# Convolution block with residual, then top-two mixture-of-experts feed-forward over tokens

A Trainium2 kernel in raw Bass, and a series of changes to it. Each change is traced through the code, then its result is given.

Eight chunks of 512 tokens pass through normalisation, a convolution with residual, and a router that picks two experts per token; PE, ACT, DVE and Pool each run their own in-order stream of calls. Expert weights are centred on PE into the `ps_c` banks and split by ACT and DVE into a head and a tail in `wall3`. Pool scatters each token row to `zsa` at its first expert's slot, and SP loads rows back through the eight-slot ring `zt`. A loop over 38 units of two tiles applies the experts: 19 units for each token's first expert, whose partial rows are scattered to `zsb`, then 19 for the second, scattered to `out`. Semaphore counts alone order the engines, and PSUM banks are handed from one phase to the next under those counts.

## The inputs

The reference program's inputs, by name, type and shape:

~~~text
x: float32 [16, 16, 16, 128]
L0_conv_kernel: float32 [3, 3, 16, 128]
L0_conv_bias: float32 [128]
L0_ffn_router_w: float32 [8, 128]
L0_ffn_w_gate: float32 [8, 128, 256]
L0_ffn_w_up: float32 [8, 128, 256]
L0_ffn_w_down: float32 [8, 256, 128]
~~~

## The kernel

This version passes the check below. Parts that the changes do not touch are left out, as marked.

~~~python
from contextlib import ExitStack
import numpy as np
import concourse.bass as bass
from concourse import mybir
ALU = mybir.AluOpType
ACT = mybir.ActivationFunctionType
AX = mybir.AxisListType
F32 = mybir.dt.float32
F32R = mybir.dt.float32r
BF16 = mybir.dt.bfloat16
U32 = mybir.dt.uint32
I32 = mybir.dt.int32
P = 128
IMG, HH, WW = 2, 16, 16
PAIRS = HH // 2
N = IMG * HH * WW
TT = N // P
CHUNKS = 8
TOK = CHUNKS * N
E = 8
H = 256
GROUPS = 8
GC = P // GROUPS
CH = 2
HC = P // CH
HG = GROUPS // CH
BANDS = 2 * 3
EPS_CONV, EPS_FFN = 1e-6, 1e-5
BATCHES = [(n, n + 1) for n in range(CHUNKS)]
LAST = len(BATCHES) - 1
EARLY = 4
BATCH_OF = [b for b, (c0, c1) in enumerate(BATCHES) for _ in range(c0, c1)]
BT = TT
CAP = TOK + P
NULL = E * CAP
EARLY_TOK = BATCHES[EARLY][1] * N
T1 = -(-(EARLY_TOK - (E - 1) * (P - 1)) // P)
TILES = (TOK + (E - 1) * (P - 1)) // P
TA = TILES - T1
TILES += (T1 + TA + TILES) % 2
U1, U2, U3 = T1 // 2, (T1 + TA) // 2, (T1 + TA + TILES) // 2
UNITS = U3
TABLE_UNIT = U1 - 3
X_GROUPS = [(0, 1), (1, 2), (2, 4), (4, 6), (6, 8)]
META = P
RSTD, WA, WB, SLOT_A, SLOT_B, TOKEN = (META + i for i in range(6))
ROW_A = META + 6
ACC = ROW_A
ROW_B = ROW_A + P
WROW = 2 * 2 * H + 2 * P
RING = 8
NOWHERE = 1 << 20
ROUND = 12582912.0
def metaformer_moe(nc, x_rows, x_pairs, conv_k, conv_b, router, gate_up_w, down_w, out):
    zsa = nc.dram_tensor("zsa", [NULL + P, ROW_A], F32, kind="Internal").ap()
    zsb = nc.dram_tensor("zsb", [NULL + P, ROW_B], F32, kind="Internal").ap()
    with ExitStack() as ctx:
        def sb(name, shape, dt=F32):
            return ctx.enter_context(nc.sbuf_tensor(name, shape, dt))
        def sem(name):
            return ctx.enter_context(nc.semaphore(name))
# ... lines 62 to 104 left out
        row_off = sb("row_off", [P, 2])
        free = sb("free", [P, 1])
        ceil_a, rem = sb("ceil_a", [P, 2, E]), sb("rem", [P, 2, E])
        tri2 = sb("tri2", [P, 2, E, E])
        ends2, skip2 = sb("ends2", [P, 2, E]), sb("skip2", [P, 2, E])
        by2 = sb("by2", [P, 5, E])
        sum2, row2, entry2 = sb("sum2", [P, 5]), sb("row2", [P, 2]), sb("entry2", [P, 5])
        tab1, tab2 = sb("tab1", [1, 2 * T1], I32), sb("tab2", [1, 5 * TILES], I32)
        base_i = sb("base_i", [1, 2 * E], I32)
        zt = sb("zt", [P, RING, 2, ROW_B])
        z_hi = [sb(f"z_hi{b}", [P, 2, P], F32R) for b in range(2)]
        z_lo = [sb(f"z_lo{b}", [P, 2, P], F32R) for b in range(2)]
        sg = [sb(f"sg{b}", [P, 2, H]) for b in range(2)]
        hh = [sb(f"hh{b}", [P, 2, H]) for b in range(2)]
        hT = [sb(f"hT{b}", [P, 2, H]) for b in range(2)]
        def bank(name, cols=N):
            return ctx.enter_context(nc.psum_tensor(name, [P, cols], F32))
# ... lines 122 to 181 left out
        def through_ring(u):
            return 32 * (u // RING + 1)
        @block.sync
        def _(sp):
# ... lines 186 to 214 left out
            load_xp(CHUNKS - 1)
            sp.dma_start(wall3[:, :, 4 * H:5 * H].bitcast(F32), down_w).then_inc(down_loaded, 16)
            sp.wait_ge(nulls_ready, 1)
            sp.dma_start(zsa[NULL:NULL + P, :], nulls[:, 0:ROW_A]).then_inc(null_tiles, 16)
            sp.dma_start(zsb[0:P, :], nulls[:]).then_inc(null_tiles, 16)
            def load_units(first, last, src, width, tab, row0, need0=None):
                held = 2 * (last - first)
                _, rows = nc.values_load_multi_w_load_instructions(
                    tab[0:1, row0:row0 + held], engines=[mybir.EngineType.SP], min_val=0, max_val=NULL,
                    skip_runtime_bounds_check_because="the table's rows are clamped to the null tile on the chip")
                for u in range(first, last):
                    if need0 is not None:
                        at = need0 + 2 * (u - first) + 1
                        need = sp.value_load(tab[0:1, at:at + 1], min_val=T1, max_val=T1 + TA)
                        sp.wait_ge(landed, need)
                    if u >= RING:
                        sp.wait_ge(stored[u % RING], through_ring(u - RING))
                    for s in range(2):
                        sp.dma_start(zt[:, u % RING, s, 0:width], src[bass.ds(rows[2 * (u - first) + s], P), :]
                                     ).then_inc(zt_loaded[u % RING], 16)
            def load_set(lo, hi, src, width, tab, row0, need0=None):
                for first, last in [(lo, lo + 1)] + [(f, min(f + 3, hi)) for f in range(lo + 1, hi, 3)]:
                    i = 2 * (first - lo)
                    load_units(first, last, src, width, tab, row0 + i,
                               None if need0 is None else need0 + i)
            for n in range(BATCHES[EARLY][1]):
                sp.wait_ge(scattered[n], 16 * TT)
            sp.wait_ge(table_ready, 1)
            load_set(0, U1, zsa, ROW_A, tab1, T1)
            sp.wait_ge(regions_ready, 1)
            _, ends_at = nc.values_load_multi_w_load_instructions(
                base_i[0:1, :], engines=[mybir.EngineType.SP], min_val=0, max_val=NULL,
                skip_runtime_bounds_check_because="a region's count is at most all the tokens")
            for e in range(E - 1):
                sp.dma_start(zsa[bass.ds(ends_at[e], P), :], nulls[:, 0:ROW_A]).then_inc(a_padded, 16)
            for n in range(BATCHES[EARLY][1], CHUNKS):
                sp.wait_ge(scattered[n], 16 * TT)
            sp.wait_ge(null_tiles, 32)
            sp.wait_ge(a_padded, 16 * (E - 1))
            sp.wait_ge(table_ready, 2)
            load_set(U1, U2 - 3, zsa, ROW_A, tab2, 2 * TILES)
            for e in range(1, E):
                sp.dma_start(zsb[bass.ds(ends_at[E + e], P), :], nulls[:]).then_inc(b_padded, 16)
            load_set(U2 - 3, U2, zsa, ROW_A, tab2, 2 * TILES + 2 * (U2 - 3 - U1))
            sp.wait_ge(b_padded, 16 * (E - 1))
            load_set(U2, U3, zsb, ROW_B, tab2, 3 * TILES, 4 * TILES)
            for u in range(UNITS - RING, UNITS):
                sp.wait_ge(stored[u % RING], through_ring(u))
        @block.tensor
        def _(pe):
            def keep_warm(bank, times):
                for _ in range(times):
                    nc.tensor.matmul(bank[:, 0:P], ident[:], ident[:], start=True, stop=True)
            def centre_router():
                pe.wait_ge(cmat2_ready, 1)
                pe.wait_ge(rw_loaded, 16)
                for h in range(CH):
                    last = nc.tensor.matmul(ps_rw[:, h * E:(h + 1) * E], cmat2[:, h].rearrange("p k c -> p (k c)"), rwt[:],
                                            start=True, stop=True)
                last.then_inc(rwc_ready, 1)
            def centre(e):
                pe.wait_ge(ew_loaded[e], 16)
                if e > 3:
                    pe.wait_ge(w_lo_ready, e - 3)
                nc.tensor.matmul(ps_c[e], cmat[:], ew[:, e], start=True, stop=True).then_inc(centred, 1)
            def transpose_x(n):
                pe.wait_ge(xn_ready, n + 1)
# ... lines 282 to 303 left out
            def rows_and_logits(n):
                b = BATCH_OF[n]
                pe.wait_ge(t_ready, CH * n + 2)
                if n >= 2:
                    pe.wait_ge(t_copied, n - 1)
                else:
                    pe.wait_ge(w_lo_ready, n + 5)
                rows = ps_t[n % 2].rearrange("p (b k h c) -> p b k h c", b=IMG, k=2, h=CH)
                for i in range(IMG):
                    for h in range(CH):
                        last = nc.tensor.transpose(rows[:, i, :, h, :], xp[:, n, h, i * P:(i + 1) * P], ident[:])
                last.then_inc(t_rows_ready, 1)
                if n == 0:
                    pe.wait_ge(rwp_ready, 2)
                if n == BATCHES[b][0]:
                    if b < 2:
                        pe.wait_ge(w_lo_ready, 7 + b)
                    else:
                        pe.wait_ge(slots_ready, b - 1)
                at = (n - BATCHES[b][0]) * TT * E
                for i in range(IMG):
                    lo = at + i * 2 * E
                    for h in range(CH):
                        last = nc.tensor.matmul(ps_route[b][:, lo:lo + 2 * E], xp[:, n, h, i * P:(i + 1) * P],
                                                rwp[:, h].rearrange("p k e -> p (k e)"), start=h == 0, stop=h == CH - 1)
                last.then_inc(logits_ready, 1)
            def rank(b):
                held = (BATCHES[b][1] - BATCHES[b][0]) * TT
                pe.wait_ge(mask_ready, b + 1)
                dst = ranks_of(b)
                nc.tensor.matmul(dst, upper[:], mask[:, BT - held:BT + 1, :], start=True, stop=False)
                for t in range(held):
                    last = nc.tensor.matmul(dst[:, t + 1:held + 1, :], ones[:],
                                            mask[:, BT - held + t:BT - held + t + 1, :].broadcast_to([P, held - t, 2 * E]),
                                            start=False, stop=t == held - 1)
                last.then_inc(rank_ready, 1)
            def table(i, entry, cols, tiles):
                pe.wait_ge(entry_ready, i + 1)
                for c in range(cols):
                    last = nc.tensor.matmul(ps_table[0:1, c * tiles:(c + 1) * tiles],
                                            entry[0:tiles, c:c + 1], ident[0:tiles, 0:tiles], start=True, stop=True)
                last.then_inc(table_ps_ready, 1)
            def expert_of(u, i):
                tab, lo = (tab1, 2 * u) if u < U1 else (tab2, 2 * (u - U1) if u < U2 else TILES + 2 * (u - U2))
                _, at = nc.values_load_multi_w_load_instructions(
                    tab[0:1, lo + i:lo + i + 1], engines=[mybir.EngineType.PE], min_val=0, max_val=(E - 1) * WROW,
                    skip_runtime_bounds_check_because="the table's experts are clamped to the last one on the chip")
                return at[0]
            def transpose_z(u):
                pe.wait_ge(zt_loaded[u % RING], through_ring(u))
                if u >= 1:
                    pe.wait_ge(z_hi_ready, u)
                    pe.wait_ge(z_lo_ready, u)
                for s in range(2):
                    last = nc.tensor.transpose(ps_z[:, s * P:(s + 1) * P], zt[:, u % RING, s, 0:P], ident[:])
                last.then_inc(zT_ready, 1)
            def gate_up(u, s, at):
                if s == 0:
                    pe.wait_ge(z_hi_ready, u + 1)
                    if u >= 2:
                        pe.wait_ge(h_ready, u - 1)
                hi, lo = wall[:, bass.ds(at[s], 2 * H)], wall[:, bass.ds(at[s] + 2 * H, 2 * H)]
                dst = ps_gu[u % 2][:, s * N:(s + 1) * N]
                following = []
                nc.tensor.matmul(dst, z_hi[u % 2][:, s, :], hi, start=True, stop=False)
                if s == 1 and u + 1 < UNITS:
                    if u + 1 == U1:
                        pe.wait_ge(table_ready, 2)
                    following.append(expert_of(u + 1, 0))
                nc.tensor.matmul(dst, z_hi[u % 2][:, s, :], lo, start=False, stop=False)
                if s == 1 and u + 1 < UNITS:
                    following.append(expert_of(u + 1, 1))
                if s == 0:
                    pe.wait_ge(z_lo_ready, u + 1)
                nc.tensor.matmul(dst, z_lo[u % 2][:, s, :], hi, start=False, stop=True).then_inc(gu_ready, 1)
                return following
            def transpose_h(u):
# ... lines 381 to 386 left out
                last.then_inc(hps_ready, 1)
            def down(u, at):
                pe.wait_ge(hT_ready, u + 1)
                if u >= 2:
                    pe.wait_ge(y_ready, u - 1)
                for s in range(2):
                    for j in range(2):
                        last = nc.tensor.matmul(ps_y[u % 2][:, s * P:(s + 1) * P], hT[u % 2][:, s, j * P:(j + 1) * P],
                                                wall[:, bass.ds(at[s] + 4 * H + j * P, P)].bitcast(F32),
                                                start=j == 0, stop=j == 1)
                last.then_inc(yps_ready, 1)
            pe.wait_ge(ident_ready, 1)
            keep_warm(ps_y1, 11)
            centre_router()
            centre(0)
            centre(1)
            transpose_x(0)
            centre(2)
            pe.wait_ge(ck_loaded[0], 16)
            pe.wait_ge(rwp_ready, 2)
            for n in range(CHUNKS):
                conv(n, 0)
                if n + 1 < CHUNKS:
# ... lines 410 to 423 left out
                    conv(n, 1, range(0, 2))
                    table(0, entry1, 2, T1)
                    conv(n, 1, range(2, BANDS))
                if n == 0:
                    for e in range(4, E):
                        centre(e)
            keep_warm(ps_y0, 2)
            rows_and_logits(CHUNKS - 1)
            rank(LAST - 1)
            pe.wait_ge(w_lo_ready, E)
            pe.wait_ge(down_loaded, 16)
            pe.wait_ge(table_ready, 1)
            transpose_z(0)
            keep_warm(ps_y0, 2)
            at = {0: [expert_of(0, 0), expert_of(0, 1)]}
            for u in range(UNITS + 2):
                if u < UNITS:
                    if u == 0:
                        pe.wait_ge(t_ready, CH * CHUNKS)
                    if u == 1:
                        pe.wait_ge(t_copied, CHUNKS)
                    gate_up(u, 0, at[u])
                if u == 2:
                    rank(LAST)
                if u == UNITS - 1:
                    gate_up(u, 1, at[u])
                if u >= 2:
                    if u == 3:
                        pe.wait_ge(slots_ready, LAST + 1)
                    down(u - 2, at[u - 2])
                if u + 1 < UNITS:
                    if u == TABLE_UNIT + 1:
                        pe.wait_ge(table_ready, 2)
                    transpose_z(u + 1)
                if 1 <= u <= UNITS:
                    if u == 1:
                        pe.wait_ge(slots_ready, LAST)
                    transpose_h(u - 1)
                if u < UNITS - 1:
                    at[u + 1] = gate_up(u, 1, at[u])
                if u == TABLE_UNIT:
                    pe.wait_ge(z_hi_ready, u + 2)
                    pe.wait_ge(z_lo_ready, u + 2)
                    table(1, entry2, 5, TILES)
        @block.scalar
        def _(act):
            def normalise_x(n):
                group = [i for i, (c0, c1) in enumerate(X_GROUPS) if c0 <= n < c1][0]
                act.wait_ge(rstd1_ready, group + 1)
                if n >= 2:
                    act.wait_ge(xnT_ready, n - 1)
                out4 = xn[n % 2][:].rearrange("p (h b) (k c) -> p h b k c", h=CH, k=2)
                for t in range(TT):
                    i = n * TT + t
                    last = nc.scalar.activation(out4[:, :, t // 2, t % 2, :],
                                                xt[:, i, :].rearrange("p (h c) -> p h c", h=CH),
                                                ACT.Identity, bias=nmr1[:, i:i + 1], scale=rstd1[:, i:i + 1])
                last.then_inc(xn_ready, 1)
# ... lines 482 to 485 left out
            def pad_both(n):
                act.wait_ge(xnT_ready, n + 1)
                if n >= 2:
                    act.wait_ge(conv_ready, CH * (n - 1))
                pads(n, 0, pad_even)
                if n >= 1:
                    pads(n, 1, pad_odd)
            def add_bias(n):
                act.wait_ge(xp_loaded[n], 16)
                for h in range(CH):
                    last = nc.scalar.activation(xp[:, n, h], xp[:, n, h], ACT.Identity, bias=bias[:, h:h + 1])
                last.then_inc(xb_ready, 1)
            def copy_rows(n):
                act.wait_ge(t_rows_ready, n + 1)
                nc.scalar.copy(zr[:, n * TT:(n + 1) * TT, 0:P], ps_t[n % 2].rearrange("p (t c) -> p t c", c=P)
                               ).then_inc(t_copied, 1)
            def weigh(b):
                c0, c1 = BATCHES[b]
                act.wait_ge(gap_ready, b + 1)
                if b >= 1:
                    act.wait_ge(w_ready, b)
                nc.scalar.activation(th[:], gap_n[:], ACT.Tanh).then_inc(th_ready, 1)
                act.wait_ge(rh_ready, b + 1)
                nc.scalar.activation(zr[:, c0 * TT:c1 * TT, RSTD], rh[:, c0 * TT:c1 * TT], ACT.Copy, scale=2.0
                                     ).then_inc(rstd_written, 1)
            def weight_heads(e):
                act.wait_ge(centred, e + 1)
                nc.scalar.copy(wall3[:, e, 0:2 * H], ps_c[e]).then_inc(w_hi_ready, 1)
            def router_blocks():
                act.wait_ge(rwc_ready, 1)
                act.wait_ge(rwp_zeroed, 1)
                for k, (rows, _) in enumerate(parities):
                    nc.scalar.copy(rwp[rows, :, k, :], ps_rw[rows, :].rearrange("p (h e) -> p h e", h=CH)
                                   ).then_inc(rwp_ready, 1)
            def z_heads(u):
                act.wait_ge(zT_ready, u + 1)
                if u >= 2:
                    act.wait_ge(gu_ready, 2 * u - 2)
                nc.scalar.copy(z_hi[u % 2][:].rearrange("p s c -> p (s c)"), ps_z[:, 0:2 * P]).then_inc(z_hi_ready, 1)
            def silu(u, s):
                act.wait_ge(gu_ready, 2 * u + s + 1)
                if u >= 2 and s == 0:
                    act.wait_ge(h_ready, u - 1)
                nc.scalar.activation(sg[u % 2][:, s, :], ps_gu[u % 2][:, s * N:s * N + H], ACT.Silu,
                                     scale=zt[:, u % RING, s, RSTD:RSTD + 1]).then_inc(sg_ready, 1)
            def h_cols(u):
                act.wait_ge(hps_ready, u + 1)
                if u >= 2:
                    act.wait_ge(yps_ready, u - 1)
                nc.scalar.copy(hT[u % 2][:].rearrange("p s c -> p (s c)"), ps_h[:]).then_inc(hT_ready, 1)
            act.dma_start(bias[:], conv_b).then_inc(bias_loaded, 16)
            act.dma_start(rwt[:], router).then_inc(rw_loaded, 16)
            act.wait_ge(neghalf_ready, 1)
            nc.scalar.activation(th[:], neghalf[:, 0:BT], ACT.Silu)
            normalise_x(0)
            router_blocks()
            act.wait_ge(pads_zeroed, 2)
            pad_both(0)
            weight_heads(0)
            weight_heads(1)
            normalise_x(1)
            weight_heads(2)
            act.wait_ge(bias_loaded, 16)
            add_bias(0)
            for n in range(CHUNKS):
                if n >= 2:
                    weigh(n - 2)
                if n + 1 < CHUNKS:
                    pad_both(n + 1)
                if n == 0:
                    weight_heads(3)
                if n >= 1:
                    copy_rows(n - 1)
                if n + 2 < CHUNKS:
                    normalise_x(n + 2)
                if n + 1 < CHUNKS:
                    add_bias(n + 1)
# ... lines 563 to 580 left out
        def _(dve):
            def stats_x(n):
                dve.wait_ge(x_loaded[n], 16)
                for t in range(0, TT, 2):
                    i = n * TT + t
                    last = nc.vector.bn_stats(bn1[:, i:i + 2, :].rearrange("p t k -> p (t k)"),
                                              xt[:, i:i + 2, :].rearrange("p t c -> p c t"))
                last.then_inc(bn1_ready, 1)
            def variance_x(group):
                c0, c1 = X_GROUPS[group]
                i = slice(c0 * TT, c1 * TT)
                dve.wait_ge(bn1_ready, c1)
                nc.vector.tensor_scalar(ve1[:, i], bn1[:, i, 2], 1.0 / P, EPS_CONV, ALU.mult, ALU.add
                                        ).then_inc(ve1_ready, 1)
            def shift_x(group):
                c0, c1 = X_GROUPS[group]
                i = slice(c0 * TT, c1 * TT)
                dve.wait_ge(rstd1_made, group + 1)
                nc.vector.scalar_tensor_tensor(nmr1[:, i], bn1[:, i, 1], -1.0, rstd1[:, i], ALU.mult, ALU.mult
                                               ).then_inc(rstd1_ready, 1)
            def pad_odd_of_first():
                rows, par = parities[1]
                dve.wait_ge(xnT_ready, 1)
                nc.vector.tensor_copy(pad[0][rows, :, par:par + PAIRS, 1:1 + WW],
                                      ps_x[0][rows, :].rearrange(banded, q=CH * IMG, j=PAIRS)).then_inc(pad_odd, 1)
            def weight_tails(e):
                dve.wait_ge(w_hi_ready, e + 1)
                nc.vector.tensor_tensor(wall3[:, e, 2 * H:4 * H], ps_c[e], wall3[:, e, 0:2 * H].bitcast(F32),
                                        ALU.subtract).then_inc(w_lo_ready, 1)
            def residual(n, h):
                dve.wait_ge(conv_ready, CH * n + h + 1)
                if h == 0:
                    dve.wait_ge(xb_ready, n + 1)
                nc.vector.scalar_tensor_tensor(xp[:, n, h], ps_conv[h], negbias[:, h:h + 1], xp[:, n, h],
                                               ALU.max, ALU.add).then_inc(t_ready, 1)
            def stats_t(n):
                dve.wait_ge(t_copied, n + 1)
                for t in range(0, TT, 2):
                    i = n * TT + t
                    last = nc.vector.bn_stats(bn2[:, i:i + 2, :].rearrange("p t k -> p (t k)"),
                                              zr[:, i:i + 2, 0:P].rearrange("p t c -> p c t"))
                last.then_inc(bn2_ready, 1)
            def variance_t(b):
                c0, c1 = BATCHES[b]
                i = slice(c0 * TT, c1 * TT)
                dve.wait_ge(bn2_ready, c1)
                nc.vector.tensor_scalar(ve2[:, i], bn2[:, i, 2], 4.0 / P, 4.0 * EPS_FFN, ALU.mult, ALU.add
                                        ).then_inc(ve2_ready, 1)
            def top_two(b):
                c = (BATCHES[b][1] - BATCHES[b][0]) * TT
                logits = logits_of(b)
                dve.wait_ge(logits_ready, BATCHES[b][1])
                for t in range(c):
                    last = nc.vector.max(top[:, t, :], logits[:, t, :])
                last.then_inc(top_made, 1)
                dve.wait_ge(top_made, b + 1)
                for t in range(c):
                    last = nc.vector.max_index(top_id[:, t, :], top[:, t, :], logits[:, t, :])
                last.then_inc(ids_found, 1)
                nc.vector.tensor_tensor(gap[:, 0:c], top[:, 0:c, 0], top[:, 0:c, 1], ALU.subtract).then_inc(gap_made, 1)
            def order_pair(b):
                c = (BATCHES[b][1] - BATCHES[b][0]) * TT
# ... lines 643 to 656 left out
            def scale_gap(b):
                c0, c1 = BATCHES[b]
                c = (c1 - c0) * TT
                dve.wait_ge(gap_made, b + 1)
                dve.wait_ge(gap_step, 2 * b + 1)
                nc.vector.scalar_tensor_tensor(gap2[:, 0:c], sign[:, 0:c], 0.5, gap[:, 0:c], ALU.subtract, ALU.mult
                                               ).then_inc(gap_step, 1)
                dve.wait_ge(gap_step, 2 * b + 2)
                dve.wait_ge(rh_ready, b + 1)
                if b >= 1:
                    dve.wait_ge(th_ready, b)
                nc.vector.scalar_tensor_tensor(gap_n[:, 0:c], gap2[:, 0:c], 2.0, rh[:, c0 * TT:c1 * TT],
                                               ALU.mult, ALU.mult).then_inc(gap_ready, 1)
            def slots(b):
                c0, c1 = BATCHES[b]
                c = (c1 - c0) * TT
                ranks = ranks_of(b)
                start = ecap[:].rearrange("p k e -> p (k e)") if b == 0 else base[:, b - 1, :]
                if b >= 1:
                    dve.wait_ge(base_ready, b)
                dve.wait_ge(rank_ready, b + 1)
                nc.vector.tensor_tensor(place[:, 0:c], ranks[:, 0:c, :],
                                        start.rearrange("p (o e) -> p o e", o=1).broadcast_to([P, c, 2 * E]), ALU.add
                                        ).then_inc(slot_step, 1)
                nc.vector.tensor_tensor(base[:, b, :], ranks[:, c, :], start, ALU.add).then_inc(base_ready, 1)
                if b == LAST:
                    dve.wait_ge(base_ready, LAST + 1)
                    nc.vector.tensor_copy(base_i[:], base[0:1, LAST, :]).then_inc(regions_ready, 1)
                dve.wait_ge(slot_step, 3 * b + 1)
                nc.vector.tensor_tensor(chosen[:, 0:c], mask[:, BT - c:BT, :], place[:, 0:c], ALU.mult
                                        ).then_inc(slot_step, 1)
                dve.wait_ge(slot_step, 3 * b + 2)
                nc.vector.tensor_reduce(slot_f[:, 0:c], chosen[:, 0:c].rearrange("p t (k e) -> p t k e", k=2),
                                        AX.X, ALU.add).then_inc(slot_step, 1)
                dve.wait_ge(slot_step, 3 * b + 3)
                nc.vector.tensor_copy(zr[:, c0 * TT:c1 * TT, SLOT_A:SLOT_B + 1].bitcast(U32), slot_f[:, 0:c]
                                      ).then_inc(slots_ready, 1)
            def write_weights(b):
                c0, c1 = BATCHES[b]
                i = slice(c0 * TT, c1 * TT)
                c = (c1 - c0) * TT
                dve.wait_ge(th_ready, b + 1)
                nc.vector.scalar_tensor_tensor(zr[:, i, WA], th[:, 0:c], 1.0, rh[:, i], ALU.add, ALU.mult)
                nc.vector.scalar_tensor_tensor(zr[:, i, WB], th[:, 0:c], 1.0, rh[:, i], ALU.subtract, ALU.mult,
                                               reverse0=True).then_inc(w_ready, 1)
# ... lines 702 to 735 left out
            def early_used():
                dve.wait_ge(table1_step, 10)
                nc.vector.tensor_tensor(used[:, 0:E], upto[:, 1:E + 1], upto[:, 0:E], ALU.subtract
                                        ).then_inc(table1_step, 1)
                dve.wait_ge(table1_step, 11)
                nc.vector.tensor_tensor(cap_d[:], used[:, 1:E + 1], used[:, 0:E], ALU.subtract).then_inc(table1_step, 1)
                nc.vector.scalar_tensor_tensor(row_off[:, 0:1], used[:, 0:1], float(P), tile_row[:], ALU.mult, ALU.add
                                               ).then_inc(table1_step, 1)
            def full_counts():
# ... lines 745 to 762 left out
                nc.vector.scalar_tensor_tensor(skip2[:, 0], cap_d[:], float(P), skip2[:, 0], ALU.mult, ALU.add
                                               ).then_inc(table2_step, 1)
            def full_table():
                dve.wait_ge(table2_step, 7)
                nc.vector.tensor_scalar(free[:], ends2[:, 1, E - 1:E], -1.0, float(TILES), ALU.mult, ALU.add
                                        ).then_inc(table2_step, 1)
                dve.wait_ge(table2_step, 9)
                nc.vector.tensor_scalar(ends2[:, 1], ends2[:, 1], free[:], None, ALU.add)
                nc.vector.tensor_scalar(skip2[:, 1, 0:1], free[:], -float(P), float(CAP), ALU.mult, ALU.add
                                        ).then_inc(table2_step, 1)
                dve.wait_ge(table2_step, 10)
                nc.vector.tensor_scalar(by2[:, 0:2], ends2[:], tile_id[:], float(WROW), ALU.is_le, ALU.mult)
                nc.vector.scalar_tensor_tensor(by2[:, 2:4], ends2[:], tile_id[:], skip2[:], ALU.is_le, ALU.mult)
                nc.vector.scalar_tensor_tensor(row_off[:, 1:2], ends2[:, 1, 0:1], tile_id[:], tile_row[:],
                                               ALU.is_le, ALU.mult)
                nc.vector.scalar_tensor_tensor(by2[:, 4], ends2[:, 1], tile_id[:], rem[:, 0], ALU.is_le, ALU.mult
                                               ).then_inc(table2_step, 1)
                dve.wait_ge(table2_step, 11)
                nc.vector.tensor_reduce(sum2[:], by2[:], AX.X, ALU.add).then_inc(table2_step, 1)
                dve.wait_ge(table2_step, 12)
                nc.vector.tensor_scalar(entry2[:, 0:2], sum2[:, 0:2], float((E - 1) * WROW), None, ALU.min)
                nc.vector.tensor_tensor(row2[:], sum2[:, 2:4], row_off[:], ALU.add).then_inc(table2_step, 1)
                dve.wait_ge(table2_step, 13)
                nc.vector.tensor_scalar(entry2[:, 2:4], row2[:], float(NULL), None, ALU.min)
                nc.vector.tensor_scalar(entry2[:, 4:5], sum2[:, 4:5], float(T1), None, ALU.add).then_inc(entry_ready, 1)
            def full_row():
                dve.wait_ge(table_ps_ready, 2)
                nc.vector.tensor_copy(tab2[:], ps_table[0:1, 0:5 * TILES]).then_inc(table_ready, 1)
            def z_tails(u):
                dve.wait_ge(z_hi_ready, u + 1)
                if u >= 2:
                    dve.wait_ge(gu_ready, 2 * u - 2)
                nc.vector.tensor_tensor(z_lo[u % 2][:].rearrange("p s c -> p (s c)"), ps_z[:, 0:2 * P],
                                        z_hi[u % 2][:].rearrange("p s c -> p (s c)").bitcast(F32), ALU.subtract
                                        ).then_inc(z_lo_ready, 1)
            def gated(u):
                dve.wait_ge(sg_ready, 2 * u + 2)
                if u >= 2:
                    dve.wait_ge(hps_ready, u - 1)
                nc.vector.tensor_tensor(hh[u % 2][:], ps_gu[u % 2].rearrange("p (s c) -> p s c", s=2)[:, :, H:2 * H],
                                        sg[u % 2][:], ALU.mult).then_inc(h_ready, 1)
            def add_rows(u):
                w, held = (WA, 0) if u < U2 else (WB, ACC)
                dve.wait_ge(yps_ready, u + 1)
                for s in range(2):
                    row = zt[:, u % RING, s]
                    last = nc.vector.scalar_tensor_tensor(row[:, ACC:ACC + P], ps_y[u % 2][:, s * P:(s + 1) * P],
                                                          row[:, w:w + 1], row[:, held:held + P], ALU.mult, ALU.add)
                last.then_inc(y_ready, 1)
            nc.vector.memset(rwp[:], 0.0).then_inc(rwp_zeroed, 1)
            for b in range(2):
                nc.vector.memset(pad[b][:], 0.0).then_inc(pads_zeroed, 1)
            nc.vector.memset(mask[:, BT, :], 0.0)
            nc.vector.memset(gap_n[:], 0.0)
            nc.vector.memset(upto[:, 0:1], 0.0)
            nc.vector.memset(used[:, E:E + 1], 0.0)
            nc.vector.memset(ones[:], 1.0).then_inc(consts_ready, 1)
            dve.wait_ge(cmat_ready, 1)
            nc.vector.tensor_copy(cmat2[:], cmat[:].rearrange("p (h k c) -> p h k c", h=CH, k=1)
                                  .broadcast_to([P, CH, 2, HC])).then_inc(cmat2_ready, 1)
            stats_x(0)
            variance_x(0)
            dve.wait_ge(bias_loaded, 16)
            nc.vector.tensor_scalar(negbias[:], bias[:], -1.0, None, ALU.mult).then_inc(negbias_ready, 1)
            stats_x(1)
            variance_x(1)
            shift_x(0)
            dve.wait_ge(upper_made, 2)
            nc.vector.tensor_copy(upper[:], upper_f[:]).then_inc(upper_ready, 1)
            shift_x(1)
            dve.wait_ge(pads_zeroed, 2)
            pad_odd_of_first()
            weight_tails(0)
            weight_tails(1)
            stats_x(2)
            weight_tails(2)
            stats_x(3)
            variance_x(2)
            dve.wait_ge(negbias_ready, 1)
            dve.wait_ge(consts_ready, 1)
            dve.wait_ge(iod_ready, 5)
            rounding_constants()
            for n in range(CHUNKS):
# ... lines 846 to 852 left out
                    stats_x(2 * n + 2)
                    stats_x(2 * n + 3)
                    variance_x(n + 2)
                residual(n, 0)
                if n == 0:
                    shift_x(2)
                    for e in range(3, E):
                        weight_tails(e)
                if n >= 2:
                    slots(n - 2)
                    write_weights(n - 2)
                if n == CHUNKS - 1:
                    early_row()
# ... lines 866 to 868 left out
                    top_two(n - 1)
                    residual(n, 1)
                    order_pair(n - 1)
                    scale_gap(n - 1)
                if n == CHUNKS - 2:
                    early_table()
            slots(LAST - 1)
            z_tails(0)
            write_weights(LAST - 1)
            stats_t(CHUNKS - 1)
            variance_t(LAST)
            z_tails(1)
            gated(0)
            top_two(LAST)
            order_pair(LAST)
            z_tails(2)
            scale_gap(LAST)
            early_used()
            gated(1)
            slots(LAST)
            write_weights(LAST)
            for u in range(2, UNITS + 2):
                if u == TABLE_UNIT + 1:
                    full_row()
                if u != TABLE_UNIT:
                    add_rows(u - 2)
                if u + 1 < UNITS:
                    z_tails(u + 1)
                if u == TABLE_UNIT:
                    add_rows(u - 2)
                if u < UNITS:
                    gated(u)
                if u == 2:
                    full_counts()
                if u == 3:
                    full_table()
        @block.gpsimd
        def _(pool):
            last_row = nc.gpsimd.to_reg(NULL - 1)
            last_token = nc.gpsimd.to_reg(TOK - 1)
            def rstd_x(group):
                c0, c1 = X_GROUPS[group]
                i = slice(c0 * TT, c1 * TT)
                pool.wait_ge(ve1_ready, group + 1)
                nc.gpsimd.tensor_tensor(rstd1[:, i], ve1[:, i], neghalf[:, 0:(c1 - c0) * TT], ALU.pow
                                        ).then_inc(rstd1_made, 1)
            def half_rstd_t(b):
                c0, c1 = BATCHES[b]
                i = slice(c0 * TT, c1 * TT)
                pool.wait_ge(ve2_ready, b + 1)
                nc.gpsimd.tensor_tensor(rh[:, i], ve2[:, i], neghalf[:, 0:(c1 - c0) * TT], ALU.pow
                                        ).then_inc(rh_ready, 1)
            def dispatch(n, first, last):
                if first == 0:
                    pool.wait_ge(w_ready, n + 1)
                    pool.wait_ge(rstd_written, n + 1)
                for i in range(n * TT + first, n * TT + last):
                    nc.gpsimd.indirect_dma_start(
                        zsa, bass.IndirectOffsetOnAxis(zr[:, i, SLOT_A:SLOT_A + 1].bitcast(U32), 0),
                        zr[:, i, :], None, bounds_check=last_row, oob_is_err=False
                    ).then_inc(scattered[n], 16)
            def pass_on(u):
                pool.wait_ge(y_ready, u + 1)
                for s in range(2):
                    row = zt[:, u % RING, s]
                    nc.gpsimd.indirect_dma_start(
                        zsb, bass.IndirectOffsetOnAxis(row[:, SLOT_B:SLOT_B + 1].bitcast(U32), 0),
                        row, None, bounds_check=last_row, oob_is_err=False
                    ).then_inc(stored[u % RING], 16)
            def report_landed(u):
                pool.wait_ge(stored[u % RING], through_ring(u))
                nc.gpsimd.sem_inc(landed, 2)
            def put_out(u):
                pool.wait_ge(y_ready, u + 1)
                for s in range(2):
                    row = zt[:, u % RING, s]
                    nc.gpsimd.indirect_dma_start(
                        out, bass.IndirectOffsetOnAxis(row[:, TOKEN:TOKEN + 1].bitcast(U32), 0),
                        row[:, ACC:ACC + P], None, bounds_check=last_token, oob_is_err=False
                    ).then_inc(stored[u % RING], 16)
            nc.gpsimd.memset(ident[:], 0.0).then_inc(ident_zeroed, 1)
            nc.gpsimd.memset(neghalf[:], -0.5).then_inc(neghalf_ready, 1)
# ... lines 951 to 973 left out
            nc.gpsimd.iota(ecap[:], pattern=[[0, 2], [CAP, E]], base=0, channel_multiplier=0,
                           allow_small_or_imprecise_dtypes=True).then_inc(iod_ready, 1)
            nc.gpsimd.iota(tile_id[:], pattern=[[0, 1]], base=0, channel_multiplier=1,
                           allow_small_or_imprecise_dtypes=True).then_inc(iod_ready, 1)
            nc.gpsimd.iota(tile_row[:], pattern=[[0, 1]], base=0, channel_multiplier=P,
                           allow_small_or_imprecise_dtypes=True).then_inc(iod_ready, 1)
            rstd_x(2)
            nc.gpsimd.iota(zr[:, :, TOKEN].bitcast(I32), pattern=[[P, CHUNKS * TT]], base=0, channel_multiplier=1
                           ).then_inc(ids_ready, 1)
            nc.gpsimd.memset(nulls[:], 0.0).then_inc(nulls_zeroed, 1)
            pool.wait_ge(nulls_zeroed, 1)
            nc.gpsimd.memset(nulls[:, SLOT_A:TOKEN + 1].bitcast(U32), NOWHERE).then_inc(nulls_ready, 1)
            pool.wait_ge(ids_ready, 1)
            rstd_x(3)
            half_rstd_t(0)
            rstd_x(4)
            for n in range(CHUNKS - 1):
                dispatch(n, 0, TT // 2)
                half_rstd_t(n + 1)
                dispatch(n, TT // 2, TT)
            dispatch(CHUNKS - 1, 0, TT)
            for u in range(U2):
                if 2 <= u < U2 - 1:
                    report_landed(u - 2)
                if u >= U2 - 2:
                    report_landed(u - 1)
                pass_on(u)
            report_landed(U2 - 1)
            for u in range(U2, U3):
                put_out(u)
def kernel(x, L0_conv_kernel, L0_conv_bias, L0_ffn_router_w, L0_ffn_w_gate, L0_ffn_w_up, L0_ffn_w_down):
    import concourse.bacc as bacc
    from concourse.bass_utils import run_bass_kernel_spmd
    gate, up, down = (np.asarray(w) for w in (L0_ffn_w_gate, L0_ffn_w_up, L0_ffn_w_down))
# ... lines 1008 to 1017 left out
    arrays = {
# ... lines 1019 to 1021 left out
        "conv_b": np.tile(np.asarray(L0_conv_bias).reshape(CH, HC).T, (2, 1)),
# ... lines 1023 to 1028 left out
    args = [nc.dram_tensor(k, a.shape, mybir.dt.from_np(a.dtype), kind="ExternalInput").ap()
            for k, a in arrays.items()]
    out = nc.dram_tensor("out", [TOK, P], F32, kind="ExternalOutput").ap()
# ... lines 1032 to 1035 left out
~~~

## The check

Each version is built for the chip and then run in the instruction-level simulator with its race detector on. The run must end, and the outputs must be finite and agree with the reference within bounds. A version can fail by a data race (a PSUM bank conflict among them), a semaphore race, a deadlock, NaN or inf, wrong values, a read of memory that it has not written, or a refusal by the build. The simulator fills memory that was never written with NaN and refuses most reads of bytes that still belong to an earlier tile.

## Change 1, to the kernel above

~~~diff
--- before.py
+++ after.py
@@ -252,10 +252,10 @@
             sp.wait_ge(null_tiles, 32)
             sp.wait_ge(a_padded, 16 * (E - 1))
             sp.wait_ge(table_ready, 2)
-            load_set(U1, U2 - 3, zsa, ROW_A, tab2, 2 * TILES)
+            load_set(U1, U1 + 4, zsa, ROW_A, tab2, 2 * TILES)
             for e in range(1, E):
                 sp.dma_start(zsb[bass.ds(ends_at[E + e], P), :], nulls[:]).then_inc(b_padded, 16)
-            load_set(U2 - 3, U2, zsa, ROW_A, tab2, 2 * TILES + 2 * (U2 - 3 - U1))
+            load_set(U1 + 4, U2, zsa, ROW_A, tab2, 2 * TILES + 8)
             sp.wait_ge(b_padded, 16 * (E - 1))
             load_set(U2, U3, zsb, ROW_B, tab2, 3 * TILES, 4 * TILES)
             for u in range(UNITS - RING, UNITS):
@@ -396,10 +396,11 @@
                                                 start=j == 0, stop=j == 1)
                 last.then_inc(yps_ready, 1)
             pe.wait_ge(ident_ready, 1)
-            keep_warm(ps_y1, 11)
+            keep_warm(ps_y1, 5)
             centre_router()
             centre(0)
             centre(1)
+            keep_warm(ps_y1, 4)
             transpose_x(0)
             centre(2)
             pe.wait_ge(ck_loaded[0], 16)
@@ -434,7 +435,7 @@
             pe.wait_ge(down_loaded, 16)
             pe.wait_ge(table_ready, 1)
             transpose_z(0)
-            keep_warm(ps_y0, 2)
+            keep_warm(ps_y0, 4)
             at = {0: [expert_of(0, 0), expert_of(0, 1)]}
             for u in range(UNITS + 2):
                 if u < UNITS:
@@ -443,8 +444,6 @@
                     if u == 1:
                         pe.wait_ge(t_copied, CHUNKS)
                     gate_up(u, 0, at[u])
-                if u == 2:
-                    rank(LAST)
                 if u == UNITS - 1:
                     gate_up(u, 1, at[u])
                 if u >= 2:
@@ -455,6 +454,8 @@
                     if u == TABLE_UNIT + 1:
                         pe.wait_ge(table_ready, 2)
                     transpose_z(u + 1)
+                if u == 2:
+                    rank(LAST)
                 if 1 <= u <= UNITS:
                     if u == 1:
                         pe.wait_ge(slots_ready, LAST)
@@ -538,10 +539,10 @@
             act.wait_ge(neghalf_ready, 1)
             nc.scalar.activation(th[:], neghalf[:, 0:BT], ACT.Silu)
             normalise_x(0)
-            router_blocks()
+            weight_heads(0)
             act.wait_ge(pads_zeroed, 2)
             pad_both(0)
-            weight_heads(0)
+            router_blocks()
             weight_heads(1)
             normalise_x(1)
             weight_heads(2)
@@ -553,6 +554,7 @@
                 if n + 1 < CHUNKS:
                     pad_both(n + 1)
                 if n == 0:
+                    weight_heads(2)
                     weight_heads(3)
                 if n >= 1:
                     copy_rows(n - 1)
@@ -885,17 +887,15 @@
             scale_gap(LAST)
             early_used()
             gated(1)
-            slots(LAST)
-            write_weights(LAST)
             for u in range(2, UNITS + 2):
                 if u == TABLE_UNIT + 1:
                     full_row()
-                if u != TABLE_UNIT:
-                    add_rows(u - 2)
+                add_rows(u - 2)
                 if u + 1 < UNITS:
                     z_tails(u + 1)
-                if u == TABLE_UNIT:
-                    add_rows(u - 2)
+                if u == 2:
+                    slots(LAST)
+                    write_weights(LAST)
                 if u < UNITS:
                     gated(u)
                 if u == 2:
~~~

The change reorders the warm-up matmuls, `router_blocks`, the `weight_heads` calls, `rank(LAST)`, `slots(LAST)` and the zsb padding, with a `weight_heads(2)` call added at `n == 0`. Two things are to be checked: whether each count of `w_hi_ready` that `weight_tails(e)` awaits means expert `e`'s head is in `wall3`, and whether `keep_warm(ps_y1, 4)` writes no bank holding unread results of `centre_router` or `centre`.

`weight_heads(e)` copies `ps_c[e]` into `wall3[:, e, 0:2 * H]` and adds one to `w_hi_ready`; its only wait is `act.wait_ge(centred, e + 1)`. `weight_tails(e)` reads those columns behind `dve.wait_ge(w_hi_ready, e + 1)`, so count `e + 1` has to be the head of expert `e`. ACT now issues heads 0, 1 and 2 before its loop, then 2 again, then 3, which bring the counts 1, 2, 3, 4 and 5.

`weight_tails(3)` waits for 4, and the repeated `weight_heads(2)` supplies it. `weight_heads(3)`, which stores expert 3's head, stands behind that on ACT's queue. DVE is thus free to subtract columns of `wall3` that were never written. Experts 4 to 7 are released one head early in the same way.

The repeated copy also rewrites the head of expert 2 without waiting for `weight_tails(2)`, which reads it; those bytes are already written, so that read meets no empty memory. `keep_warm(ps_y1, 4)` does not decide: the count is one ahead whatever bank it writes.

Verdict: it reads memory that it has not written, or goes out of bounds.

Result: the version read memory that it had not written, or went out of bounds.

~~~text
RuntimeError: Attempt to read data for sbuf tensor wall (id: 26) accessed memory that's uninitialized
~~~

## Change 2, to the kernel above

~~~diff
--- before.py
+++ after.py
@@ -427,14 +427,12 @@
                 if n == 0:
                     for e in range(4, E):
                         centre(e)
-            keep_warm(ps_y0, 2)
             rows_and_logits(CHUNKS - 1)
-            rank(LAST - 1)
             pe.wait_ge(w_lo_ready, E)
             pe.wait_ge(down_loaded, 16)
             pe.wait_ge(table_ready, 1)
             transpose_z(0)
-            keep_warm(ps_y0, 2)
+            rank(LAST - 1)
             at = {0: [expert_of(0, 0), expert_of(0, 1)]}
             for u in range(UNITS + 2):
                 if u < UNITS:
@@ -496,7 +494,7 @@
                     last = nc.scalar.activation(xp[:, n, h], xp[:, n, h], ACT.Identity, bias=bias[:, h:h + 1])
                 last.then_inc(xb_ready, 1)
             def copy_rows(n):
-                act.wait_ge(t_rows_ready, n + 1)
+                act.wait_ge(bn2_ready, n + 1)
                 nc.scalar.copy(zr[:, n * TT:(n + 1) * TT, 0:P], ps_t[n % 2].rearrange("p (t c) -> p t c", c=P)
                                ).then_inc(t_copied, 1)
             def weigh(b):
@@ -614,11 +612,11 @@
                 nc.vector.scalar_tensor_tensor(xp[:, n, h], ps_conv[h], negbias[:, h:h + 1], xp[:, n, h],
                                                ALU.max, ALU.add).then_inc(t_ready, 1)
             def stats_t(n):
-                dve.wait_ge(t_copied, n + 1)
+                dve.wait_ge(t_rows_ready, n + 1)
                 for t in range(0, TT, 2):
                     i = n * TT + t
                     last = nc.vector.bn_stats(bn2[:, i:i + 2, :].rearrange("p t k -> p (t k)"),
-                                              zr[:, i:i + 2, 0:P].rearrange("p t c -> p c t"))
+                                              ps_t[n % 2][:, t * P:(t + 2) * P].rearrange("p (t c) -> p c t", t=2))
                 last.then_inc(bn2_ready, 1)
             def variance_t(b):
                 c0, c1 = BATCHES[b]
@@ -872,11 +870,11 @@
                     scale_gap(n - 1)
                 if n == CHUNKS - 2:
                     early_table()
+            stats_t(CHUNKS - 1)
+            variance_t(LAST)
             slots(LAST - 1)
             z_tails(0)
             write_weights(LAST - 1)
-            stats_t(CHUNKS - 1)
-            variance_t(LAST)
             z_tails(1)
             gated(0)
             top_two(LAST)
@@ -922,6 +920,7 @@
                 if first == 0:
                     pool.wait_ge(w_ready, n + 1)
                     pool.wait_ge(rstd_written, n + 1)
+                    pool.wait_ge(t_copied, n + 1)
                 for i in range(n * TT + first, n * TT + last):
                     nc.gpsimd.indirect_dma_start(
                         zsa, bass.IndirectOffsetOnAxis(zr[:, i, SLOT_A:SLOT_A + 1].bitcast(U32), 0),
~~~

The change makes `stats_t` read `ps_t` directly, runs `copy_rows` after it, adds a `t_copied` wait to `dispatch`, and moves `rank(LAST - 1)` behind `transpose_z(0)`. Two things are to be checked: whether `ps_t[n % 2]` stays unwritten until both `stats_t` and `copy_rows` have read it, and whether the waits on `bn2_ready`, `t_rows_ready` and `rank_ready` form no cycle among the engines.

`rows_and_logits(n)` fills `ps_t[n % 2]` and raises `t_rows_ready`. `stats_t(n)` waits for `n + 1` and reads the bank with two `bn_stats`; the Trainium skill, "PSUM — Partial Sum Buffer", calls VectorE's queue strict FIFO, so `bn2_ready` on the second covers both. `copy_rows(n)` waits for `bn2_ready` `n + 1`. The next writer, `rows_and_logits(n + 2)`, waits for `t_copied` `n + 1`, and unit 1's `gate_up` for 8, so both reads precede each rewrite.

From pass 2 on, DVE's printed calls of pass `n` need two things from ACT: `add_bias(n)` of pass `n - 1` for `residual(n, 0)`, and `weigh(n - 2)` for `write_weights(n - 2)`. Both stand ahead of `copy_rows(n - 1)`. After the loop `stats_t(CHUNKS - 1)` needs `rows_and_logits(CHUNKS - 1)`, PE's first call there.

`rank(LAST - 1)` now follows `transpose_z(0)`, whose load needs `scattered[0]` to `scattered[4]` and the early table; DVE's part of that work stands inside its loop, ahead of `slots(LAST - 1)`, which awaits `rank_ready` 7. No circle closes.

Verdict: it passes the check.

Result: the version passed the check.

## Change 3, to the kernel above

This one passes the check and is taken as given; a later change starts from it.

~~~diff
--- before.py
+++ after.py
@@ -252,10 +252,10 @@
             sp.wait_ge(null_tiles, 32)
             sp.wait_ge(a_padded, 16 * (E - 1))
             sp.wait_ge(table_ready, 2)
-            load_set(U1, U2 - 3, zsa, ROW_A, tab2, 2 * TILES)
+            load_set(U1, U1 + 4, zsa, ROW_A, tab2, 2 * TILES)
             for e in range(1, E):
                 sp.dma_start(zsb[bass.ds(ends_at[E + e], P), :], nulls[:]).then_inc(b_padded, 16)
-            load_set(U2 - 3, U2, zsa, ROW_A, tab2, 2 * TILES + 2 * (U2 - 3 - U1))
+            load_set(U1 + 4, U2, zsa, ROW_A, tab2, 2 * TILES + 8)
             sp.wait_ge(b_padded, 16 * (E - 1))
             load_set(U2, U3, zsb, ROW_B, tab2, 3 * TILES, 4 * TILES)
             for u in range(UNITS - RING, UNITS):
@@ -396,10 +396,11 @@
                                                 start=j == 0, stop=j == 1)
                 last.then_inc(yps_ready, 1)
             pe.wait_ge(ident_ready, 1)
-            keep_warm(ps_y1, 11)
+            keep_warm(ps_y1, 5)
             centre_router()
             centre(0)
             centre(1)
+            keep_warm(ps_y1, 4)
             transpose_x(0)
             centre(2)
             pe.wait_ge(ck_loaded[0], 16)
@@ -434,7 +435,7 @@
             pe.wait_ge(down_loaded, 16)
             pe.wait_ge(table_ready, 1)
             transpose_z(0)
-            keep_warm(ps_y0, 2)
+            keep_warm(ps_y0, 4)
             at = {0: [expert_of(0, 0), expert_of(0, 1)]}
             for u in range(UNITS + 2):
                 if u < UNITS:
@@ -443,8 +444,6 @@
                     if u == 1:
                         pe.wait_ge(t_copied, CHUNKS)
                     gate_up(u, 0, at[u])
-                if u == 2:
-                    rank(LAST)
                 if u == UNITS - 1:
                     gate_up(u, 1, at[u])
                 if u >= 2:
@@ -455,6 +454,8 @@
                     if u == TABLE_UNIT + 1:
                         pe.wait_ge(table_ready, 2)
                     transpose_z(u + 1)
+                if u == 2:
+                    rank(LAST)
                 if 1 <= u <= UNITS:
                     if u == 1:
                         pe.wait_ge(slots_ready, LAST)
@@ -538,10 +539,10 @@
             act.wait_ge(neghalf_ready, 1)
             nc.scalar.activation(th[:], neghalf[:, 0:BT], ACT.Silu)
             normalise_x(0)
-            router_blocks()
+            weight_heads(0)
             act.wait_ge(pads_zeroed, 2)
             pad_both(0)
-            weight_heads(0)
+            router_blocks()
             weight_heads(1)
             normalise_x(1)
             weight_heads(2)
@@ -885,17 +886,15 @@
             scale_gap(LAST)
             early_used()
             gated(1)
-            slots(LAST)
-            write_weights(LAST)
             for u in range(2, UNITS + 2):
                 if u == TABLE_UNIT + 1:
                     full_row()
-                if u != TABLE_UNIT:
-                    add_rows(u - 2)
+                add_rows(u - 2)
                 if u + 1 < UNITS:
                     z_tails(u + 1)
-                if u == TABLE_UNIT:
-                    add_rows(u - 2)
+                if u == 2:
+                    slots(LAST)
+                    write_weights(LAST)
                 if u < UNITS:
                     gated(u)
                 if u == 2:
~~~

## Change 4, on top of change 3

This one passes the check and is taken as given; a later change starts from it.

~~~diff
--- before.py
+++ after.py
@@ -834,9 +834,8 @@
             dve.wait_ge(pads_zeroed, 2)
             pad_odd_of_first()
             weight_tails(0)
+            stats_x(2)
             weight_tails(1)
-            stats_x(2)
-            weight_tails(2)
             stats_x(3)
             variance_x(2)
             dve.wait_ge(negbias_ready, 1)
@@ -857,7 +856,7 @@
                 residual(n, 0)
                 if n == 0:
                     shift_x(2)
-                    for e in range(3, E):
+                    for e in range(2, E):
                         weight_tails(e)
                 if n >= 2:
                     slots(n - 2)
~~~

## Change 5, on top of change 2

~~~diff
--- before.py
+++ after.py
@@ -427,12 +427,14 @@
                 if n == 0:
                     for e in range(4, E):
                         centre(e)
+            keep_warm(ps_y0, 2)
             rows_and_logits(CHUNKS - 1)
+            rank(LAST - 1)
             pe.wait_ge(w_lo_ready, E)
             pe.wait_ge(down_loaded, 16)
             pe.wait_ge(table_ready, 1)
             transpose_z(0)
-            rank(LAST - 1)
+            keep_warm(ps_y0, 2)
             at = {0: [expert_of(0, 0), expert_of(0, 1)]}
             for u in range(UNITS + 2):
                 if u < UNITS:
@@ -854,7 +856,7 @@
                 residual(n, 0)
                 if n == 0:
                     shift_x(2)
-                    for e in range(3, E):
+                    for e in range(2, E):
                         weight_tails(e)
                 if n >= 2:
                     slots(n - 2)
@@ -870,35 +872,33 @@
                     scale_gap(n - 1)
                 if n == CHUNKS - 2:
                     early_table()
+            z_tails(0)
+            slots(LAST - 1)
+            z_tails(1)
+            write_weights(LAST - 1)
             stats_t(CHUNKS - 1)
             variance_t(LAST)
-            slots(LAST - 1)
-            z_tails(0)
-            write_weights(LAST - 1)
-            z_tails(1)
+            top_two(LAST)
             gated(0)
-            top_two(LAST)
             order_pair(LAST)
-            z_tails(2)
-            scale_gap(LAST)
-            early_used()
-            gated(1)
-            slots(LAST)
-            write_weights(LAST)
-            for u in range(2, UNITS + 2):
-                if u == TABLE_UNIT + 1:
+            for u in range(UNITS + 2):
+                if u >= 2:
+                    add_rows(u - 2)
+                if u + 1 == U1 - 2:
+                    dve.wait_ge(z_hi_ready, u + 2)
                     full_row()
-                if u != TABLE_UNIT:
-                    add_rows(u - 2)
-                if u + 1 < UNITS:
+                if u >= 1 and u + 1 < UNITS:
                     z_tails(u + 1)
-                if u == TABLE_UNIT:
-                    add_rows(u - 2)
-                if u < UNITS:
+                if u == 1:
+                    scale_gap(LAST)
+                    early_used()
+                    slots(LAST)
+                if 1 <= u < UNITS:
                     gated(u)
+                if u == 1:
+                    write_weights(LAST)
+                    full_counts()
                 if u == 2:
-                    full_counts()
-                if u == 3:
                     full_table()
         @block.gpsimd
         def _(pool):
@@ -918,6 +918,7 @@
                                         ).then_inc(rh_ready, 1)
             def dispatch(n, first, last):
                 if first == 0:
+                    pool.wait_ge(slots_ready, n + 1)
                     pool.wait_ge(w_ready, n + 1)
                     pool.wait_ge(rstd_written, n + 1)
                     pool.wait_ge(t_copied, n + 1)
~~~

The change restores the PE order around `rank(LAST - 1)`, widens the `weight_tails` loop to `range(2, E)`, restructures the DVE unit loop and adds a `slots_ready` wait. Two things are to be checked: whether every `w_lo_ready` count that `centre(e)` awaits means its `ps_c` slot has been fully read, and whether DVE's order of `z_tails`, `stats_t` and `full_row` leaves `table` and `copy_rows` reachable.

`weight_tails(e)` reads `ps_c[e]` and adds one to `w_lo_ready`; `centre(e)` with `e > 3` waits for `e - 3`, the count meant for the tail of expert `e - 4`. `ps_c` thus repeats after four experts, and `centre(6)` may rewrite the bank of `ps_c[2]` at count 3. DVE runs tails 0, 1 and 2 before its loop, and `range(2, E)` runs `weight_tails(2)` again in the first pass.

The first `weight_tails(2)` brings 3 and releases `centre(6)`. The second waits only for `w_hi_ready` 3, already met, and reads `ps_c[2]` behind `residual(0, 0)` and `shift_x(2)`. No count orders this read against PE's write of the same bank, and expert 2's tail can be formed from expert 6's weights.

In unit 4 `full_row()` now stands ahead of `z_tails(5)` and waits for `table_ps_ready` 2. PE's `table(1, entry2, 5, TILES)` stands behind a wait for `z_lo_ready` 6, which `z_tails(5)` brings. That is a deadlock too, but the race in the first chunk is met before any unit starts.

Verdict: it fails with a data race.

Result: the version failed with a data race.

~~~text
PsumBankConflict: PSUM bank conflict (core 0): DVE READ(ps_h) and the earlier PE WRITE(ps_h) both use PSUM bank 6, partitions 0-31, and nothing orders them: the earlier instruction is PE instruction #40 and engine DVE is only synchronized with PE instructions through #26. Two engines may not access one 2048-byte PSUM bank within the same 32-partition quadrant at the same time, reads included and whether or not their bytes overlap (here partitions 0-127 on PE and 0-127 on DVE): the bank is one single-ported RAM per partition and the hardware does not arbitrate. On trn2 the NEFF runs to completion and NRT reports TRAINIUM_NC_ERROR_TYPE_PSUM_COLLISION (NRT_EXEC_COMPLETED_WITH_ERR, code 1004), a colliding read can return corrupted data and a colliding Activation or DVE write is mostly dropped; measured for every pairing of a PE write, an Activation read or write and a DVE read or write in one block, clean across quadrants and across banks. Order the two with a semaphore wait, or put them on different banks. (neuron-cc's scheduler fences such pairs, in a pass concourse does not run; Tile serializes the accesses to each PSUM bank.)
[cut]
~~~

## Change 6, on top of change 4

~~~diff
--- before.py
+++ after.py
@@ -51,6 +51,9 @@
 RING = 8
 NOWHERE = 1 << 20
 ROUND = 12582912.0
+TAIL = range(U2 - 3, U2)
+COUNTED = 2 * TAIL[0]
+HELD_BACK = 2 * (TAIL[-1] + RING - U2)
 def metaformer_moe(nc, x_rows, x_pairs, conv_k, conv_b, router, gate_up_w, down_w, out):
     zsa = nc.dram_tensor("zsa", [NULL + P, ROW_A], F32, kind="Internal").ap()
     zsb = nc.dram_tensor("zsb", [NULL + P, ROW_B], F32, kind="Internal").ap()
@@ -108,8 +111,9 @@
         tri2 = sb("tri2", [P, 2, E, E])
         ends2, skip2 = sb("ends2", [P, 2, E]), sb("skip2", [P, 2, E])
         by2 = sb("by2", [P, 5, E])
-        sum2, row2, entry2 = sb("sum2", [P, 5]), sb("row2", [P, 2]), sb("entry2", [P, 5])
-        tab1, tab2 = sb("tab1", [1, 2 * T1], I32), sb("tab2", [1, 5 * TILES], I32)
+        tail_c, tail_w = sb("tail_c", [P, len(TAIL)]), sb("tail_w", [P, len(TAIL)])
+        sum2, row2, entry2 = sb("sum2", [P, 5]), sb("row2", [P, 2]), sb("entry2", [P, 5 + len(TAIL)])
+        tab1, tab2 = sb("tab1", [1, 2 * T1], I32), sb("tab2", [1, 5 * TILES + len(TAIL) * HELD_BACK], I32)
         base_i = sb("base_i", [1, 2 * E], I32)
         zt = sb("zt", [P, RING, 2, ROW_B])
         z_hi = [sb(f"z_hi{b}", [P, 2, P], F32R) for b in range(2)]
@@ -225,8 +229,16 @@
                 for u in range(first, last):
                     if need0 is not None:
                         at = need0 + 2 * (u - first) + 1
-                        need = sp.value_load(tab[0:1, at:at + 1], min_val=T1, max_val=T1 + TA)
+                        need = sp.value_load(tab[0:1, at:at + 1], min_val=T1, max_val=COUNTED)
+                        levels = []
+                        for c, a in enumerate(TAIL):
+                            if u - RING < a <= u - 3:
+                                at = 5 * TILES + c * HELD_BACK + 2 * (u - U2) + 1
+                                levels.append((a, sp.value_load(tab[0:1, at:at + 1], min_val=through_ring(a) - 32,
+                                                                max_val=through_ring(a))))
                         sp.wait_ge(landed, need)
+                        for a, level in levels:
+                            sp.wait_ge(stored[a % RING], level)
                     if u >= RING:
                         sp.wait_ge(stored[u % RING], through_ring(u - RING))
                     for s in range(2):
@@ -342,6 +354,11 @@
                 for c in range(cols):
                     last = nc.tensor.matmul(ps_table[0:1, c * tiles:(c + 1) * tiles],
                                             entry[0:tiles, c:c + 1], ident[0:tiles, 0:tiles], start=True, stop=True)
+                if i == 1:
+                    for c in range(len(TAIL)):
+                        lo = cols * tiles + c * HELD_BACK
+                        last = nc.tensor.matmul(ps_table[0:1, lo:lo + HELD_BACK], entry[0:HELD_BACK, cols + c:cols + c + 1],
+                                                ident[0:HELD_BACK, 0:HELD_BACK], start=True, stop=True)
                 last.then_inc(table_ps_ready, 1)
             def expert_of(u, i):
                 tab, lo = (tab1, 2 * u) if u < U1 else (tab2, 2 * (u - U1) if u < U2 else TILES + 2 * (u - U2))
@@ -785,10 +802,16 @@
                 nc.vector.tensor_tensor(row2[:], sum2[:, 2:4], row_off[:], ALU.add).then_inc(table2_step, 1)
                 dve.wait_ge(table2_step, 13)
                 nc.vector.tensor_scalar(entry2[:, 2:4], row2[:], float(NULL), None, ALU.min)
-                nc.vector.tensor_scalar(entry2[:, 4:5], sum2[:, 4:5], float(T1), None, ALU.add).then_inc(entry_ready, 1)
+                nc.vector.tensor_scalar(entry2[:, 4:5], sum2[:, 4:5], float(T1), float(COUNTED), ALU.add, ALU.min)
+                nc.vector.tensor_scalar(tail_w[:], tail_c[:], sum2[:, 4:5], -32.0, ALU.subtract, ALU.mult
+                                        ).then_inc(table2_step, 1)
+                dve.wait_ge(table2_step, 14)
+                level = through_ring(TAIL[0])
+                nc.vector.tensor_scalar(entry2[:, 5:5 + len(TAIL)], tail_w[:], float(level - 32), float(level),
+                                        ALU.max, ALU.min).then_inc(entry_ready, 1)
             def full_row():
                 dve.wait_ge(table_ps_ready, 2)
-                nc.vector.tensor_copy(tab2[:], ps_table[0:1, 0:5 * TILES]).then_inc(table_ready, 1)
+                nc.vector.tensor_copy(tab2[:], ps_table[0:1, 0:5 * TILES + len(TAIL) * HELD_BACK]).then_inc(table_ready, 1)
             def z_tails(u):
                 dve.wait_ge(z_hi_ready, u + 1)
                 if u >= 2:
@@ -991,12 +1014,9 @@
                 dispatch(n, TT // 2, TT)
             dispatch(CHUNKS - 1, 0, TT)
             for u in range(U2):
-                if 2 <= u < U2 - 1:
+                if 2 <= u < TAIL[0] + 2:
                     report_landed(u - 2)
-                if u >= U2 - 2:
-                    report_landed(u - 1)
                 pass_on(u)
-            report_landed(U2 - 1)
             for u in range(U2, U3):
                 put_out(u)
 def kernel(x, L0_conv_kernel, L0_conv_bias, L0_ffn_router_w, L0_ffn_w_gate, L0_ffn_w_up, L0_ffn_w_down):
~~~

The change replaces the last units' `report_landed` calls by SP waits on `stored`, with levels that `full_table` computes and `tab2` carries. Two things are to be checked: whether `tail_c` holds its intended constants before `full_table` reads it, and whether `landed` capped at `COUNTED`, together with the levels on `stored`, covers every scatter into the `zsb` rows a unit loads.

The diff introduces `tail_c` with `sb("tail_c", [P, len(TAIL)])`, three columns, and names it once more: `nc.vector.tensor_scalar(tail_w[:], tail_c[:], sum2[:, 4:5], -32.0, ALU.subtract, ALU.mult` in `full_table`. The first place allocates and the second reads. The version it starts from does not contain the tensor, so the constants are never stored, and DVE's read in unit 3 takes memory that was not written.

`U2` is 19, so `TAIL` is units 16 to 18 and `COUNTED` is 32. Pool reports units 0 to 15 with 2 each, so `landed` reaches 32 and the capped wait can be met. Units 16 to 18 rest on the levels, which come from `tail_w` through `entry2` and `tab2`.

SP reads those levels behind `sp.wait_ge(table_ready, 2)`, after `full_table` and `full_row`, so the read of `tail_c` comes first. A chip holding stale bytes there would clamp them between 64 and 96, and a low level would let SP load `zsb` rows before the scatters of unit 16 land.

Verdict: it reads memory that it has not written, or goes out of bounds.

Result: the version read memory that it had not written, or went out of bounds.

~~~text
RuntimeError: Attempt to read data for sbuf tensor tail_c (id: 75) accessed memory that's uninitialized
~~~

## Change 7, on top of change 2

~~~diff
--- before.py
+++ after.py
@@ -427,12 +427,14 @@
                 if n == 0:
                     for e in range(4, E):
                         centre(e)
+            keep_warm(ps_y0, 2)
             rows_and_logits(CHUNKS - 1)
+            rank(LAST - 1)
             pe.wait_ge(w_lo_ready, E)
             pe.wait_ge(down_loaded, 16)
             pe.wait_ge(table_ready, 1)
             transpose_z(0)
-            rank(LAST - 1)
+            keep_warm(ps_y0, 2)
             at = {0: [expert_of(0, 0), expert_of(0, 1)]}
             for u in range(UNITS + 2):
                 if u < UNITS:
~~~

The change moves `rank(LAST - 1)` back to directly after `rows_and_logits(CHUNKS - 1)` and restores the two `keep_warm(ps_y0, 2)` calls. Two things are to be checked: whether both `keep_warm` calls write a bank holding nothing that `stats_t`, `copy_rows` or another reader still needs, and whether the `mask_ready` count awaited by `rank(LAST - 1)` is reached without work queued behind it on PE.

`keep_warm` writes `bank[:, 0:P]`, and its products have no reader: `down(0, …)` starts `ps_y[0]` anew with `start=j == 0`. The kernel above has the first call at the same point of PE's queue. There `ps_t[0]` holds chunk 6, whose copy PE has not yet awaited. At its second call, behind `transpose_z(0)`, `ps_z` is unread and `ps_t[1]` holds chunk 7, whose `t_copied` 8 PE awaits in unit 1. That kernel is sound, so `ps_y0` lies in none of these banks, and `stats_t`, `copy_rows` and `z_heads` keep their data. The readers of the other banks are tied to PE by the same counts as there.

`rank(LAST - 1)` waits for `mask_ready` 7. DVE issues `order_pair(6)` in its last pass, behind `top_two(6)` and `residual(7, 1)`. They need `logits_ready` 7 and `conv_ready` 16, both made in PE's chunk loop, ahead of the rank.

After the loop, `stats_t(CHUNKS - 1)` needs `t_rows_ready` 8 from `rows_and_logits(CHUNKS - 1)`, also ahead of the rank. `slots(LAST - 1)` then takes `rank_ready` 7, and `transpose_z(0)` follows on PE for `z_tails(0)`. Each engine's next call is fed by earlier ones.

Verdict: it passes the check.

Result: the version passed the check.
